# A change to a kernel

A Trainium2 kernel in Tile for eight cores. Each change is traced through the code before it is run; then its result is given, and at the end why.

## The reference

~~~python
import numpy as np
import jax
import jax.numpy as jnp
def _softmax(x, axis=-1):
    return jax.nn.softmax(x, axis=axis)
def _gelu(x):
    return jax.nn.gelu(x, approximate=True)
def _silu(x):
    return jax.nn.silu(x)
def _sigmoid(x):
    return jax.nn.sigmoid(x)
def _layernorm(x, axis=-1, eps=1e-05):
    m = jnp.mean(x, axis=axis, keepdims=True)
    v = jnp.var(x, axis=axis, keepdims=True)
    return (x - m) / jnp.sqrt(v + eps)
def _scatter_add(tgt, idx, src, axis=0):
    return tgt.at[idx].add(src)
def _segment_sum(src, seg, n):
    return jax.ops.segment_sum(src, seg, n)
kernel_name = 'mk_adaln_d1_jaxref_r8_ed8d82'
def setup_float32(seed: int=0):
    np.random.seed(seed)
    _w = jnp.asarray
    def _L0_attn_setup():
        import math
        import jax, jax.numpy as jnp
        import numpy as np
        B, T, E, H = (2, 256, 256, 16)
        D = E // H
        def _alibi_slopes(n):
            start = 2.0 ** (-2.0 ** (-(math.log2(n) - 3)))
            return np.array([start * start ** i for i in range(n)], dtype=np.float32)
        key = jax.random.key(0)
        ks = jax.random.split(key, 5)
        w_scale = 0.02
        return {'x': jax.random.normal(ks[0], (B, T, E), dtype=jnp.float32), 'Wq': jax.random.normal(ks[1], (E, E), dtype=jnp.float32) * w_scale, 'bq': jnp.zeros((E,), jnp.float32), 'Wk': jax.random.normal(ks[2], (E, E), dtype=jnp.float32) * w_scale, 'bk': jnp.zeros((E,), jnp.float32), 'Wv': jax.random.normal(ks[3], (E, E), dtype=jnp.float32) * w_scale, 'bv': jnp.zeros((E,), jnp.float32), 'Wo': jax.random.normal(ks[4], (E, E), dtype=jnp.float32) * w_scale, 'bo': jnp.zeros((E,), jnp.float32), 'slopes': jnp.asarray(_alibi_slopes(H))}
    _L0_attn_in = _L0_attn_setup()
    def _L0_ffn_setup():
        import jax, jax.numpy as jnp
        import numpy as np
        TOP_K = 4
        NUM_EXPERTS = 16
        key = jax.random.key(0)
        ks = jax.random.split(key, 6)
        B, S, H, I, E = (2, 128, 256, 224, NUM_EXPERTS)
        return {'x': jax.random.normal(ks[0], (B, S, H), dtype=jnp.float32), 'router_w': jax.random.normal(ks[1], (E, H), dtype=jnp.float32) * 0.02, 'expert_bias': jnp.zeros((E,), dtype=jnp.float32), 'gate_proj': jax.random.normal(ks[2], (E, H, I), dtype=jnp.float32) * 0.02, 'up_proj': jax.random.normal(ks[3], (E, H, I), dtype=jnp.float32) * 0.02, 'down_proj': jax.random.normal(ks[4], (E, I, H), dtype=jnp.float32) * 0.02}
    _L0_ffn_in = _L0_ffn_setup()
    _L0_c = _w((lambda *s: np.random.randn(*s).astype(np.float32) * 0.05)(1, 256))
    _L0_wmod = _w((lambda *s: np.random.randn(*s).astype(np.float32) * 0.05)(256, 6 * 256) * 256 ** (-0.5))
    _d = {'L0_attn_x': _L0_attn_in['x'], 'L0_attn_Wq': _L0_attn_in['Wq'], 'L0_attn_bq': _L0_attn_in['bq'], 'L0_attn_Wk': _L0_attn_in['Wk'], 'L0_attn_bk': _L0_attn_in['bk'], 'L0_attn_Wv': _L0_attn_in['Wv'], 'L0_attn_bv': _L0_attn_in['bv'], 'L0_attn_Wo': _L0_attn_in['Wo'], 'L0_attn_bo': _L0_attn_in['bo'], 'L0_attn_slopes': _L0_attn_in['slopes'], 'L0_ffn_router_w': _L0_ffn_in['router_w'], 'L0_ffn_expert_bias': _L0_ffn_in['expert_bias'], 'L0_ffn_gate_proj': _L0_ffn_in['gate_proj'], 'L0_ffn_up_proj': _L0_ffn_in['up_proj'], 'L0_ffn_down_proj': _L0_ffn_in['down_proj'], 'L0_c': _L0_c, 'L0_wmod': _L0_wmod}
    _x0 = _d['L0_attn_x']
    _d['L0_attn_x'] = jax.random.normal(jax.random.fold_in(jax.random.key(0), 1), (1, 1024, 256), dtype=_x0.dtype)
    del _x0
    return _d
def reference_float32(L0_attn_x, L0_attn_Wq, L0_attn_bq, L0_attn_Wk, L0_attn_bk, L0_attn_Wv, L0_attn_bv, L0_attn_Wo, L0_attn_bo, L0_attn_slopes, L0_ffn_router_w, L0_ffn_expert_bias, L0_ffn_gate_proj, L0_ffn_up_proj, L0_ffn_down_proj, L0_c, L0_wmod):
    def _L0_attn_ref(x, Wq, bq, Wk, bk, Wv, bv, Wo, bo, slopes):
        import math
        import jax, jax.numpy as jnp
        import numpy as np
        B, T, E, H = (2, 256, 256, 16)
        D = E // H
        def _alibi_slopes(n):
            start = 2.0 ** (-2.0 ** (-(math.log2(n) - 3)))
            return np.array([start * start ** i for i in range(n)], dtype=np.float32)
        b, t, e = x.shape
        h, d = (H, e // H)
        scaling = d ** (-0.5)
        q = (jnp.einsum('bte,fe->btf', x, Wq) + bq) * scaling
        k = jnp.einsum('bte,fe->btf', x, Wk) + bk
        v = jnp.einsum('bte,fe->btf', x, Wv) + bv
        q = q.reshape(b, t, h, d)
        k = k.reshape(b, t, h, d)
        v = v.reshape(b, t, h, d)
        scores = jnp.einsum('bihd,bjhd->bhij', q, k)
        pos = jnp.arange(t)
        alibi = -jnp.abs(pos[None, :] - pos[:, None]).astype(scores.dtype)
        scores = scores + slopes[:, None, None] * alibi
        probs = jax.nn.softmax(scores.astype(jnp.float32), axis=-1).astype(scores.dtype)
        out = jnp.einsum('bhij,bjhd->bihd', probs, v).reshape(b, t, e)
        return jnp.einsum('bte,fe->btf', out, Wo) + bo
    def _L0_ffn_ref(x, router_w, expert_bias, gate_proj, up_proj, down_proj):
        import jax, jax.numpy as jnp
        import numpy as np
        TOP_K = 4
        NUM_EXPERTS = 16
        logits = jnp.einsum('bsh,eh->bse', x, router_w) + expert_bias
        scores = jax.nn.softmax(logits, axis=-1)
        top_w, top_idx = jax.lax.top_k(scores, TOP_K)
        top_w = top_w / jnp.sum(top_w, axis=-1, keepdims=True)
        g = jnp.einsum('bsh,khe->bske', x, gate_proj)
        u = jnp.einsum('bsh,khe->bske', x, up_proj)
        act = jax.nn.silu(g) * u
        out = jnp.einsum('bske,keh->bskh', act, down_proj)
        sel = jnp.take_along_axis(out, top_idx[..., None], axis=2)
        return jnp.sum(sel * top_w[..., None], axis=2)
    x = L0_attn_x
    mod = (_silu(L0_c) @ L0_wmod).reshape(L0_c.shape[0], 6, 1, -1)
    sa, ca, ga, sb, cb, gb = (mod[:, 0], mod[:, 1], mod[:, 2], mod[:, 3], mod[:, 4], mod[:, 5])
    ga = (2 * (ga >= 0) - 1) * jnp.maximum(jnp.abs(ga), 0.25)
    gb = (2 * (gb >= 0) - 1) * jnp.maximum(jnp.abs(gb), 0.25)
    h = _layernorm(x, axis=-1) * (1 + ca) + sa
    x = x + ga * _L0_attn_ref(h, L0_attn_Wq, L0_attn_bq, L0_attn_Wk, L0_attn_bk, L0_attn_Wv, L0_attn_bv, L0_attn_Wo, L0_attn_bo, L0_attn_slopes)
    h = _layernorm(x, axis=-1) * (1 + cb) + sb
    x = x + gb * _L0_ffn_ref(h, L0_ffn_router_w, L0_ffn_expert_bias, L0_ffn_gate_proj, L0_ffn_up_proj, L0_ffn_down_proj)
    return x
_drawn_inputs = setup_float32
def setup_float32(seed=0):
    import zlib
    import numpy as np
    out = dict(_drawn_inputs(seed))
    spreads = {'L0_attn_bq': (0.0, 0.8),
     'L0_attn_bk': (0.0, 0.8),
     'L0_attn_bv': (0.0, 0.8),
     'L0_attn_bo': (0.0, 0.331),
     'L0_ffn_expert_bias': (0.0, 0.8)}
    factors = {'L0_attn_Wq': 8.0,
     'L0_attn_Wk': 8.0,
     'L0_attn_Wv': 8.0,
     'L0_attn_Wo': 6.051,
     'L0_attn_slopes': 8.0,
     'L0_ffn_router_w': 8.0,
     'L0_ffn_gate_proj': 8.0,
     'L0_ffn_up_proj': 8.0,
     'L0_ffn_down_proj': 8.0}
    for name, (base, spread) in spreads.items():
        noise = np.random.default_rng([zlib.crc32(name.encode()), seed]).standard_normal(out[name].shape)
        drawn = base * np.exp(spread * noise) if base else spread * noise
        out[name] = jnp.asarray(drawn.astype(out[name].dtype))
    for name, factor in factors.items():
        out[name] = (out[name] * factor).astype(out[name].dtype)
    return out
def setup_inputs():
    return {k: jnp.asarray(v).astype(jnp.bfloat16) for k, v in setup_float32(0).items()}
def reference(**inputs):
    out = reference_float32(**{k: v.astype(jnp.float32) for k, v in inputs.items()})
    return jax.tree.map(lambda v: v.astype(jnp.bfloat16), out)
~~~

## The kernel

This version passes the check below.

~~~python
import contextlib
import numpy as np
import concourse.bass as bass
from concourse import mybir
from concourse.replica_groups import get_cc_xor_peer_info
BF = mybir.dt.bfloat16
F32 = mybir.dt.float32
HF = mybir.dt.float16
ACT = mybir.ActivationFunctionType
ALU = mybir.AluOpType
SHIFT = 54.0
Z_LO, Z_HI = 1e-32, 1e34
def input_shard_spec():
    return {"L0_attn_x": (None, ("core_a", "core_b", "hbm"), None)}
def _tables():
    p = np.arange(128)
    ident = np.eye(128, dtype=np.float32)
    above = -2.0 * np.maximum(p[None, :] - p[:, None], 0).astype(np.float32)
    d = p % 32
    gm = np.zeros((128, 128), np.float32)
    cs = np.zeros((128, 4), np.float32)
    for h in range(16):
        gm[h, (h % 4) * 32:(h % 4) * 32 + 32] = 1.0
        cs[h, h // 4] = 1.0
    sg = np.where((d >= 16) & (d <= 18), -1.0, 1.0)[:, None]
    cst = np.concatenate([ident, gm, cs, above, sg, sg], axis=1).astype(np.float16)
    mk = np.zeros((8, 128, 3, 128), np.float32)
    lo = np.arange(128, dtype=np.float32)
    for pid in range(8):
        for k in range(2):
            jb = pid ^ k
            s = 1.0 if jb <= pid else -1.0
            mk[pid, d < 16, k, :] = 1.0
            mk[pid, d == 16, k, :] = s
            mk[pid, d == 17, k, :] = s * jb * 128.0
            mk[pid, d == 18, k, :] = s * lo
            mk[pid, d == 19, k, :] = 1.0
        mk[pid, d < 16, 2, :] = 1.0
        mk[pid, d == 16, 2, :] = -4.0 * (128 * pid + lo)
        mk[pid, (d == 17) | (d == 18), 2, :] = 4.0
        mk[pid, d == 19, 2, :] = -4.0 * SHIFT
    return cst, mk.reshape(8 * 128, 384).astype(np.float16)
def kernel(tc, ins, outs):
    nc = tc.nc
    out = outs[0]
    V, S, G, T = nc.vector, nc.scalar, nc.gpsimd, nc.tensor
    x = ins["L0_attn_x"]
    cst_np, mk_np = _tables()
    cst_d = nc.inline_tensor(cst_np, name="cst_tab")
    mk_d = nc.inline_tensor(mk_np, name="mk_tab")
    es = contextlib.ExitStack()
    sb = es.enter_context(tc.sbuf_pool(name="sb", bufs=1))
    pp = es.enter_context(tc.psum_pool(name="pp", bufs=1))
    Ob = [pp.tile([128, 512], F32, name=f"O{i}", offset=2048 * (6 + i)) for i in range(2)]
    Sb = [pp.tile([128, 2, 512], F32, name=f"S{i}", offset=6144 * i) for i in range(2)]
    Pj = [pp.tile([128, 512], F32, name=f"J{i}", offset=6144 * i + 4096)[:] for i in range(2)]
    Mb = [pp.tile([128, 3, 512], F32, name=f"M{i}", offset=6144 * i) for i in range(2)]
    Lb = [pp.tile([128, 2, 512], F32, name=f"L{i}", offset=6144 * i) for i in range(2)]
    Lj = [pp.tile([128, 512], F32, name=f"LJ{i}", offset=6144 * i + 4096)[:] for i in range(2)]
    rot = {"j": 0, "s": 1, "p": 0}
    def nxt(key, lst):
        rot[key] += 1
        return lst[rot[key] % len(lst)]
    def st(shape, dt, name):
        return sb.tile(shape, dt, name=name)
    xt = [st([128, 256], BF, "xt0")]
    hT = [st([128, 2, 128], HF, f"hT{k}") for k in range(2)]
    ccol = st([128, 2], BF, "ccol")
    wm = st([128, 2, 1536], BF, "wm")
    cst = st([128, 390], HF, "cst")
    mk = st([128, 384], HF, "mk")
    wqn = st([128, 2, 256], BF, "wqn")
    wkn = st([128, 2, 256], BF, "wkn")
    wvn = st([128, 2, 256], BF, "wvn")
    won = st([128, 2, 256], BF, "won")
    gk = st([16, 2, 32], BF, "gk")
    slbc = st([128, 16], BF, "slbc")
    ebbc = st([128, 16], BF, "ebbc")
    bvb = st([128, 2], BF, "bvb")
    bvc = st([128, 2], F32, "bvc")
    boc = st([128, 2], BF, "boc")
    rwn = st([16, 256], BF, "rwn")
    wgu = st([128, 4, 2, 2, 896], BF, "wgu")
    wdn = st([128, 4, 7, 256], BF, "wdn")
    junk = st([128, 512], HF, "junk")
    es.enter_context(tc.manual_schedule(engines={mybir.EngineType.PE, mybir.EngineType.Activation,
                                                 mybir.EngineType.DVE, mybir.EngineType.SP,
                                                 mybir.EngineType.Pool}))
    S.preload_act_table_set("natural_log_exp_and_others")
    V.memset(gk[:], 0.0)
    V.memset(gk[:, 0, 17:20], 1.0)
    V.memset(gk[:, 1, 16:20], 1.0)
    sl = ins["L0_attn_slopes"][:]
    with nc.allow_non_contiguous_dma("small bias vectors"):
        G.dma_start(out=slbc[:], in_=sl.partition_broadcast(128))
        G.dma_start(out=gk[:, 0, 16:17], in_=sl.rearrange("(h o) -> h o", o=1))
        G.dma_start(out=gk[:, 0, 0:16], in_=ins["L0_attn_bk"][:].rearrange("(h d) -> h d", d=16))
        G.dma_start(out=gk[:, 1, 0:16], in_=ins["L0_attn_bq"][:].rearrange("(h d) -> h d", d=16))
    kvr = [st([128, 784], HF, f"kv{k}") for k in range(1, 8)]
    V.memset(junk[:], 0.0)
    WkT = st([128, 2, 16, 32], BF, "WkT")
    WqT = st([128, 2, 16, 32], BF, "WqT")
    QBD = st([128, 4, 4, 128], HF, "QBD")
    kv0 = st([128, 2, 784], HF, "kv0")
    eps = st([128, 1], F32, "eps")
    V.memset(eps[:], 1e-5)
    V.memset(WkT[:, :, :, 16:32], 0.0)
    V.memset(WqT[:, :, :, 16:32], 0.0)
    V.memset(kv0[:, :, 512:784].rearrange("p i (h d) -> p i h d", d=17)[:, :, :, 16:17], 1.0)
    V.memset(QBD[:], 0.0)
    V.memset(kvr[0][:, 512:784].rearrange("p (h d) -> p h d", d=17)[:, :, 16:17], 1.0)
    wm_d = ins["L0_wmod"][:, :].rearrange("(p k) f -> p k f", k=2)
    def wn(ap):
        return ap.rearrange("(m p) e -> p m e", p=128)
    nc.sync.dma_start(out=xt[0][:], in_=x[0, :, :])
    nc.sync.dma_start(out=ccol[:], in_=ins["L0_c"][0, :].rearrange("(p k) -> p k", k=2))
    nc.scalar.dma_start(out=cst[:], in_=cst_d[:, :])
    nc.scalar.dma_start(out=wkn[:], in_=wn(ins["L0_attn_Wk"][:, :]))
    nc.scalar.dma_start(out=wm[:, :, 0:512], in_=wm_d[:, :, 0:512])
    pid_s = nc.sync.partition_id()
    nc.sync.dma_start(out=wqn[:], in_=wn(ins["L0_attn_Wq"][:, :]))
    nc.sync.dma_start(out=mk[:], in_=mk_d[bass.ds(pid_s * 128, 128), :])
    nc.sync.dma_start(out=wvn[:], in_=wn(ins["L0_attn_Wv"][:, :]))
    nc.sync.dma_start(out=won[:], in_=wn(ins["L0_attn_Wo"][:, :]))
    nc.sync.dma_start(out=wm[:, :, 512:1536], in_=wm_d[:, :, 512:1536])
    nc.sync.dma_start(out=rwn[:], in_=ins["L0_ffn_router_w"][:, :])
    with nc.allow_non_contiguous_dma("small bias vectors"):
        sl = ins["L0_attn_slopes"][:]
        nc.sync.dma_start(out=bvb[:], in_=ins["L0_attn_bv"][:].rearrange("(k p) -> p k", p=128))
        nc.sync.dma_start(out=boc[:], in_=ins["L0_attn_bo"][:].rearrange("(k p) -> p k", p=128))
        nc.sync.dma_start(out=ebbc[:], in_=ins["L0_ffn_expert_bias"][:].partition_broadcast(128))
    gp, up, dp = ins["L0_ffn_gate_proj"], ins["L0_ffn_up_proj"], ins["L0_ffn_down_proj"]
    dpf = dp[:, :, :].rearrange("e i h -> (e i) h").rearrange("(g p c) h -> p g c h", p=128, c=7)
    def load_gu(g, gu, k, lo=0, hi=4):
        nc.sync.dma_start(out=wgu[:, g, gu, k].rearrange("p (e i) -> p e i", i=224)[:, lo:hi],
                          in_=(gp, up)[gu][4 * g + lo:4 * g + hi].rearrange("e (p k) i -> k p e i", k=2)[k])
    ident = cst[:, 0:128]
    gmk = cst[0:16, 128:256]
    csl = cst[0:16, 256:260]
    above = cst[:, 260:388]
    sgn = cst[:, 388:389]
    mq = mk[:, 256:384]
    def warm(n, cols=512, bank=None):
        for _ in range(n):
            T.matmul((Sb[0][:, 0] if bank is None else bank)[:, 0:cols], lhsT=junk[:, 0:128], rhs=junk[:, 0:cols], start=True, stop=True)
    identb_t = st([128, 128], BF, "identb")
    mv = st([128, 2, 2], F32, "mv")
    rstd = st([128, 2], F32, "rstd")
    xh = [st([128, 256], HF, "xh0")]
    Mq4 = st([128, 4, 128], HF, "Mq4")
    bst = [st([128, 6], F32, f"bst{i}") for i in range(2)]
    def ln_stats(k):
        V.bn_stats(out=bst[k][:], in_=xt[k][:])
        if k == 0:
            V.tensor_copy(out=identb_t[:], in_=ident)
        V.bn_aggr(out=mv[:, k], in_=bst[k][:])
    def ln_rstd(a, b):
        S.activation(out=rstd[:, a:b], in_=mv[:, a:b, 1], func=ACT.Ln, bias=eps[:])
        S.activation(out=rstd[:, a:b], in_=rstd[:, a:b], func=ACT.Exp, scale=-0.5)
    def ln_norm(k):
        V.tensor_scalar(out=xh[k][:], in0=xt[k][:], scalar1=mv[:, k, 0:1], scalar2=rstd[:, k:k + 1],
                        op0=ALU.subtract, op1=ALU.mult)
    ce = st([128, 2], F32, "ce")
    sc = st([128, 2], F32, "sc")
    shl = st([128, 2, 2], BF, "shl")
    mod = st([128, 12], F32, "mod")
    mhl = st([128, 12, 2], F32, "mhl")
    wmv = wm[:].rearrange("p k (s u) -> p k s u", u=256)
    def mod_mm(lo, hi, bank=None):
        mp = (nxt("j", Pj) if bank is None else bank)[:, 0:24].rearrange("p (a b) -> p a b", b=2)
        for ch in range(lo, hi):
            s, h = ch // 2, ch % 2
            for k in range(2):
                if s in (3, 4):
                    lw = wmv[:, k, s].rearrange("p (q two) -> p two q", two=2)[:, h]
                else:
                    lw = wmv[:, k, s, h * 128:(h + 1) * 128]
                T.matmul(mp[:, ch, :], lhsT=lw, rhs=shl[:, k, :], start=(ch == lo and k == 0),
                         stop=(ch == hi - 1 and k == 1), skip_group_check=True)
        return mp
    def mod_ev(lo, hi, mp):
        V.tensor_copy(out=mhl[:, lo:hi], in_=mp[:, lo:hi])
        if lo == 0:
            V.scalar_tensor_tensor(out=mod[:, 2:4], in0=mhl[:, 2:4, 0], scalar=1.0, in1=mhl[:, 2:4, 1], op0=ALU.add,
                                   op1=ALU.add)
            V.tensor_tensor(out=mod[:, 0:2], in0=mhl[:, 0:2, 0], in1=mhl[:, 0:2, 1], op=ALU.add)
        else:
            V.tensor_tensor(out=mod[:, lo:hi], in0=mhl[:, lo:hi, 0], in1=mhl[:, lo:hi, 1], op=ALU.add)
    def wtrans(src, dt=BF, bank=None):
        ps = (nxt("j", Pj) if bank is None else bank).bitcast(dt)[:, 0:512].rearrange("p (k m f) -> p k m f", k=2, m=2)
        for kk in range(2):
            for m in range(2):
                T.transpose(ps[:, kk, m, :], src[:, m, kk * 128:(kk + 1) * 128],
                            identb_t[:] if dt == BF else ident)
        return ps
    def padview(ps):
        return ps.rearrange("p k m (h d) -> p k (m h) d", d=16)
    gl = st([16, 2, 4, 32], HF, "gl")
    acol = st([128, 2, 4], F32, "acol")
    def fr_trans(b, bank=None):
        ps = (nxt("j", Pj) if bank is None else bank[:]).bitcast(HF)[:, 0:256].rearrange("p (k t) -> p k t", k=2)
        for kk in range(2):
            T.transpose(ps[:, kk], xh[b][:, kk * 128:(kk + 1) * 128], ident)
        return ps
    def fr_mod(b, ps):
        for kk in range(2):
            V.tensor_scalar(out=hT[b][:, kk], in0=ps[:, kk], scalar1=mod[:, 2 + kk:3 + kk],
                            scalar2=mod[:, kk:kk + 1], op0=ALU.mult, op1=ALU.add)
    WkTf = WkT[:].rearrange("p k h d -> p k (h d)")
    WqTf = WqT[:].rearrange("p k h d -> p k (h d)")
    WvT = st([128, 2, 256], BF, "WvT")
    def KT(b):
        return (kv0[:, 0] if b == 0 else kvr[b - 1][:])[:, 0:512].rearrange("p (c t) -> p c t", c=4)
    def Va(b):
        return (kv0[:, 0] if b == 0 else kvr[b - 1][:])[:, 512:784].rearrange("p (h d) -> p h d", d=17)
    def fr_k_mm(b, half):
        ps = nxt("j", Pj)[:, 0:256].rearrange("p (a t) -> p a t", a=2)
        for c2 in range(2):
            cc = 2 * half + c2
            for kk in range(2):
                T.matmul(ps[:, c2], lhsT=WkTf[:, kk, cc * 128:(cc + 1) * 128], rhs=hT[b][:, kk],
                         start=(kk == 0), stop=(kk == 1))
        return ps
    def fr_k_ev(b, half, ps):
        for c2 in range(2):
            cc = 2 * half + c2
            V.scalar_tensor_tensor(out=KT(b)[:, cc], in0=mk[:, b * 128:(b + 1) * 128],
                                   scalar=acol[:, 0, cc:cc + 1], in1=ps[:, c2], op0=ALU.mult, op1=ALU.add)
    qps = [Ob[i][:, 0:256].rearrange("p (a t) -> p a t", a=2) for i in range(2)]
    def fr_q_mm(half):
        for cc in range(2 * half, 2 * half + 2):
            qp = qps[half][:, cc - 2 * half]
            T.matmul(qp, lhsT=ident, rhs=Mq4[:, cc], start=True, stop=False)
            for kk in range(2):
                T.matmul(qp, lhsT=WqTf[:, kk, cc * 128:(cc + 1) * 128], rhs=hT[0][:, kk],
                         start=False, stop=(kk == 1))
    def fr_q_ev(half, r, eng):
        h2_ = slice(2 * half, 2 * half + 2)
        rs = slice(32 * r, 32 * r + 32)
        if eng is V:
            V.tensor_scalar(out=QBD[rs, h2_, r], in0=qps[half][rs], scalar1=0.25, scalar2=None, op0=ALU.mult)
        else:
            S.activation(out=QBD[rs, h2_, r], in_=qps[half][rs], func=ACT.Copy, scale=0.25)
    def fr_v_mm(b, bank=None):
        ps = (nxt("j", Pj) if bank is None else bank)[:, 0:256]
        for kk in range(2):
            T.matmul(ps, lhsT=hT[b][:, kk], rhs=WvT[:, kk], start=(kk == 0), stop=(kk == 1))
        return ps.rearrange("p (h d) -> p h d", d=16)
    def fr_v_ev(b, src):
        if b == 0:
            for i in range(2):
                S.activation(out=kv0[:, i, 512:784].rearrange("p (h d) -> p h d", d=17)[:, :, 0:16], in_=src,
                             func=ACT.Copy)
        else:
            V.tensor_copy(out=Va(b)[:, :, 0:16], in_=src)
    slI = st([128, 4, 4, 128], HF, "slI")
    def s_diag(hh, banks=None):
        ps = nxt("s", banks or Sb)
        for c2 in range(2):
            T.matmul(ps[:, c2], lhsT=above, rhs=slI[:, 2 * hh + c2], start=True, stop=False)
        return ps
    slv = slbc[:].rearrange("p (c r) -> p c r", r=4)
    def sl_i(c):
        G.tensor_tensor(out=slI[:, c], in0=ident.unsqueeze(1).broadcast_to([128, 4, 128]),
                        in1=slv[:, c].unsqueeze(2).broadcast_to([128, 4, 128]), op=ALU.mult)
    def send_h():
        for arm in tc.SwitchCoreId([mybir.EngineType.Pool], n=128):
            info = get_cc_xor_peer_info(arm.logical, 1, node_id_4=arm.node_id_4)
            cx.remote_dma(hT[1][:], hT[0][:], remote_sem=cx.sems[6], pid=info.peer_pid, routing_id=info.peer_routing_id,
                          dma_engine_mask=info.peer_dma_mask)
            back = get_cc_xor_peer_info(arm.logical ^ 1, 1, node_id_4=arm.node_id_4)
            cx.wait_inc(cx.sems[6], bin(back.peer_dma_mask).count("1"), acquire=[hT[1][:]])
    def flip(lo, hi):
        V.tensor_scalar(out=kv0[:, 1, lo:hi], in0=kv0[:, 0, lo:hi], scalar1=sgn, scalar2=None, op0=ALU.mult)
    sl_i(0)
    cxm = tc.collective(replica_groups=[list(range(8))], shared_outs=[hT[1][:]] + [t[:] for t in kvr[1:]], sems=8)
    cx = cxm.__enter__()
    sl_i(1)
    sl_i(2)
    land = st([128, 8, 256], BF, "land")
    warm(6)
    ln_stats(0)
    S.activation(out=ce[:], in_=ccol[:], func=ACT.Exp, scale=-1.0)
    ln_rstd(0, 1)
    psk = wtrans(wkn)
    V.tensor_scalar(out=ce[:], in0=ce[:], scalar1=1.0, scalar2=None, op0=ALU.add)
    V.reciprocal(out=ce[:], in_=ce[:])
    V.tensor_tensor(out=sc[:], in0=ce[:], in1=ccol[:], op=ALU.mult)
    V.tensor_copy(out=shl[:, :, 0], in_=sc[:])
    V.tensor_tensor(out=shl[:, :, 1], in0=sc[:], in1=shl[:, :, 0], op=ALU.subtract)
    ln_norm(0)
    V.tensor_copy(out=gk[:, 1, 17:19], in_=gk[:, 0, 16:17].broadcast_to([16, 2]))
    warm(1)
    mp = mod_mm(0, 4)
    for q in range(2):
        V.tensor_tensor(out=gl[:, q], in0=gk[:, q].unsqueeze(1).broadcast_to([16, 4, 32]),
                        in1=gmk.rearrange("p (r d) -> p r d", d=32), op=ALU.mult)
    mod_ev(0, 4, mp)
    S.activation(out=WkT[:, :, :, 0:16], in_=padview(psk), func=ACT.Copy)
    def mq4(cc, eng):
        if eng is V:
            V.tensor_scalar(out=Mq4[:, cc], in0=mq, scalar1=acol[:, 1, cc:cc + 1], scalar2=None, op0=ALU.mult)
        else:
            S.activation(out=Mq4[:, cc], in_=mq, func=ACT.Copy, scale=acol[:, 1, cc:cc + 1])
    tp0 = fr_trans(0)
    psq = wtrans(wqn, bank=Sb[1][:, 0])
    aps = Ob[1][:, 0:8].rearrange("p (q c) -> p q c", q=2)
    for q in range(2):
        T.matmul(aps[:, q], lhsT=gl[:, q].rearrange("p r d -> p (r d)"), rhs=csl, start=(q == 0),
                 stop=(q == 1), skip_group_check=True)
    V.tensor_copy(out=acol[:], in_=aps)
    fr_mod(0, tp0)
    V.memset(wgu[:, 0, 0, 0, 0:1], 0.0)
    for k in range(2):
        load_gu(0, 0, k)
    sl_i(3)
    send_h()
    S.activation(out=WqT[:, :, :, 0:16], in_=padview(psq), func=ACT.Copy)
    mq4(1, S)
    mq4(0, V)
    pre = [s_diag(0)]
    mq4(2, S)
    mq4(3, V)
    fr_q_mm(0)
    psv = wtrans(wvn)
    V.tensor_copy(out=WvT[:].rearrange("p k f -> p (k f)"), in_=psv.rearrange("p k m f -> p (k m f)"))
    kp0 = fr_k_mm(0, 0)
    fr_k_ev(0, 0, kp0)
    flip(0, 256)
    fr_q_mm(1)
    for half in range(2):
        for r in range(4):
            fr_q_ev(half, r, S)
    pre.append(s_diag(1))
    vp0 = fr_v_mm(0)
    V.tensor_copy(out=Va(0)[:, :, 0:16], in_=vp0)
    G.tensor_copy(out=kv0[:, 1, 512:784], in_=kv0[:, 0, 512:784])
    kp1 = fr_k_mm(0, 1)
    fr_k_ev(0, 1, kp1)
    flip(256, 384)
    flip(384, 512)
    def exchange():
        for arm in tc.SwitchCoreId([mybir.EngineType.Pool], n=128):
            rank = arm.logical % 8
            base = arm.logical - rank
            moves, done = [], 0
            for k in range(2, 8):
                info = get_cc_xor_peer_info(base + rank, k, node_id_4=arm.node_id_4)
                done += bin(info.peer_dma_mask).count("1")
                moves.append(bass.RemoteDMATransfer(
                    dma_engine_mask=info.peer_dma_mask, srcs=[bass.Src(kv0[:, 0 if rank < rank ^ k else 1])],
                    dsts=[bass.Dst(kvr[k - 1][:], rid=info.peer_routing_id, pnc=info.peer_pid,
                                   write_sem=cx.sems[k - 2].sem)]))
            while moves:
                mask, group = 0, []
                for m in list(moves):
                    if not mask & m.dma_engine_mask:
                        mask |= m.dma_engine_mask
                        group.append(m)
                        moves.remove(m)
                cx.remote_dma_fused(group, local_sem=cx.sems[7])
            cx.wait_inc(cx.sems[7], done, acquire_for_writing=[kv0[:]], block_collective=True)
            for k in range(2, 8):
                back = get_cc_xor_peer_info(base + (rank ^ k), k, node_id_4=arm.node_id_4)
                cx.wait_inc(cx.sems[k - 2], bin(back.peer_dma_mask).count("1"), acquire=[kvr[k - 1][:]])
        cxm.__exit__(None, None, None)
    def release():
        V.memset(wgu[:, 1, 0, 0, 0:1], 0.0)
        G.memset(land[:], 0.0)
        for g in range(4):
            for gu in range(2):
                for k in range(2):
                    if g:
                        load_gu(g, gu, k)
            if g == 1:
                nc.sync.dma_start(out=wdn[:, 0], in_=dpf[:, 0])
        for g in range(1, 4):
            nc.sync.dma_start(out=wdn[:, g], in_=dpf[:, g])
    Pt = [st([128, 3, 4, 128], BF, f"P{i}") for i in range(4)]
    oh = [Ob[0][:, 136 * i:136 * i + 136].rearrange("p (h d) -> p h d", d=17) for i in range(2)]
    slots = [[(b, 2 * hh), (b, 2 * hh + 1)] for b in (0, 1) for hh in range(2)]
    rest = [(b, cc) for b in (2, 4, 3) for cc in range(4)]
    rest += [(b, cc) for hh in range(2) for b in (5, 6, 7) for cc in (2 * hh, 2 * hh + 1)]
    slots += [rest[:1]] + [rest[i:i + 3] for i in range(1, len(rest), 3)]
    def s_mm(units, late, ps=None):
        n = len(units)
        b0 = units[0][0]
        banks = Lb if late else Sb if b0 < 2 else Mb
        if n == 1:
            ps = Pj[1].unsqueeze(1)
        if ps is None:
            ps = s_diag(units[0][1] // 2, banks) if units[0][0] == 0 else nxt("s", banks)
        for i, (b, cc) in enumerate(units):
            T.matmul(ps[:, i], lhsT=KT(b)[:, cc], rhs=QBD[:, cc], start=(b != 0), stop=True)
        P = nxt("p", Pt)
        S.activation(out=P[:, 0:n].rearrange("p a r q -> p a (r q)"), in_=ps[:, 0:n], func=ACT.Exp)
        return P
    def pv_mm(units, P, first, last):
        for i, (b, cc) in enumerate(units):
            for r in range(4):
                h = 4 * cc + r
                T.matmul(oh[h // 8][:, h % 8], lhsT=P[:, i, r], rhs=Va(b)[:, h], start=first and i == 0 and r == 0,
                         stop=last and i == len(units) - 1 and r == 3, skip_group_check=True)
    def attention(slots, work, pre=(), late=False):
        pre = list(pre)
        pend = []
        n = 0
        for i, units in enumerate(slots):
            P = s_mm(units, late, pre.pop(0) if pre else None)
            pend.append((units, P))
            for f in work[i] if i < len(work) else []:
                f()
            while len(pend) > 2 and (late or i not in (2, 4)):
                pv_mm(*pend.pop(0), first=n == 0, last=False)
                n += 1
        half_norm(0)
        T.matmul(X2, lhsT=identb_t[:], rhs=xt[0][:], start=True, stop=False, skip_group_check=True)
        for m in range(2):
            T.matmul(X2[:, m * 128:(m + 1) * 128], lhsT=gab[:, 0, m:m + 1].broadcast_to([128, 128]), rhs=ident,
                     start=False, stop=False, skip_group_check=True)
        half_tr(0)
        pv_mm(*pend.pop(0), first=False, last=False)
        half_evac(0)
        warm(1, 512, Lb[0][:, 1])
        pv_mm(*pend.pop(0), first=False, last=True)
        half_norm(1)
        half_wo(0)
        warm(2, 512, Lb[0][:, 1])
        half_tr(1)
        half_evac(1)
        half_wo(1)
    sg = st([128, 2, 2], F32, "sg")
    ga = st([128, 2, 2], F32, "ga")
    wos = st([128, 2, 256], HF, "wos")
    WoT = st([128, 2, 256], HF, "WoT")
    gab = st([128, 2, 2], BF, "gab")
    gbb = st([128, 256], F32, "gbb")
    gbi = st([128, 256], F32, "gbi")
    gbs = st([128, 256], F32, "gbs")
    xg = st([128, 256], F32, "xg")
    xgs = st([128, 256], F32, "xgs")
    xgh = st([128, 2, 256], BF, "xgh")
    rsm = st([128, 1], F32, "rsm")
    rwT = st([128, 2, 16], BF, "rwT")
    ebh = st([128, 16], F32, "ebh")
    def prep0():
        mod_ev(4, 8, mod_mm(4, 8, Ob[1]))
    def prep1():
        mod_ev(8, 12, mod_mm(8, 12, Ob[1]))
        V.tensor_scalar(out=mod[:, 8:10], in0=mod[:, 8:10], scalar1=1.0, scalar2=None, op0=ALU.add)
        gv = mod[:].rearrange("p (a s k) -> p a s k", a=2, s=3)[:, :, 2]
        V.tensor_scalar(out=sg[:], in0=gv, scalar1=0.0, scalar2=2.0, op0=ALU.is_ge, op1=ALU.mult)
        V.tensor_scalar(out=sg[:], in0=sg[:], scalar1=-1.0, scalar2=None, op0=ALU.add)
        V.tensor_tensor(out=ga[:], in0=gv, in1=sg[:], op=ALU.mult)
        V.scalar_tensor_tensor(out=ga[:], in0=ga[:], scalar=0.25, in1=sg[:], op0=ALU.max, op1=ALU.mult)
        for m in range(2):
            V.tensor_scalar(out=wos[:, m], in0=won[:, m], scalar1=ga[:, 0, m:m + 1], scalar2=None,
                            op0=ALU.mult)
        V.tensor_tensor(out=gab[:, 0], in0=ga[:, 0], in1=boc[:], op=ALU.mult)
        V.tensor_copy(out=gab[:, 1], in_=ga[:, 1])
        V.tensor_copy(out=bvc[:], in_=bvb[:])
        V.tensor_scalar(out=ebh[:], in0=ebbc[:], scalar1=0.5, scalar2=None, op0=ALU.mult)
    def prep2():
        ps = wtrans(wos, HF, Ob[1][:])
        V.tensor_copy(out=WoT[:].rearrange("p k f -> p (k f)"), in_=ps.rearrange("p k m f -> p (k m f)"))
    def prep3():
        bps = Ob[1][:].rearrange("p (q m f) -> p q m f", q=2, m=2)
        for q in range(1, 2):
            for m in range(2):
                T.matmul(bps[:, q, m], lhsT=gab[:, q, m:m + 1].broadcast_to([128, 128]), rhs=ident,
                         start=True, stop=True)
        V.tensor_copy(out=gbb[:], in_=bps[:, 1].rearrange("p m f -> p (m f)"))
        V.reciprocal(out=gbi[:], in_=gbb[:])
    def prep4():
        rps = Ob[1][:].bitcast(BF)[:, 0:32].rearrange("p (k e) -> p k e", k=2)
        rwv = rwn[:].rearrange("e (p k) -> e k p", k=2)
        for k in range(2):
            T.transpose(rps[:, k], rwv[:, k], identb_t[0:16, 0:16])
        V.tensor_scalar(out=rwT[:], in0=rps, scalar1=0.5, scalar2=None, op0=ALU.mult)
    def nb_k(half):
        fr_k_ev(1, half, fr_k_mm(1, half))
    nb_l = []
    def release0():
        V.memset(wgu[:, 0, 1, 0, 0:1], 0.0)
        for k in range(2):
            load_gu(0, 1, k)
    work = [[lambda: nb_l.append(fr_k_mm(1, 0)), exchange, release0, lambda: fr_k_ev(1, 0, nb_l[0])],
            [lambda: nb_k(1), release], [lambda: fr_v_ev(1, fr_v_mm(1))], [], [], [], [prep0], [prep1], [], [prep2], [prep3], [prep4]]
    rz = st([128, 16], F32, "rz")
    an = st([128, 16, 16], HF, "an")
    aT = st([128, 2, 128], HF, "aT")
    x2 = st([128, 256], F32, "x2")
    bs2 = st([128, 6], F32, "bs2")
    mv2 = st([128, 2], F32, "mv2")
    rs2 = st([128, 1], F32, "rs2")
    x2h = st([128, 2, 128], HF, "x2h")
    h2 = st([128, 2, 128], HF, "h2")
    lg = st([128, 16], F32, "lg")
    t8 = st([128, 8], F32, "t8")
    zr = st([128, 16], F32, "zr")
    th = st([128, 16], F32, "th")
    dn = st([128, 16], F32, "dn")
    ex = st([128, 16], F32, "ex")
    wt = st([128, 16], HF, "wt")
    sm = st([128, 1], F32, "sm")
    xps_l = []
    def half_norm(i):
        hs = slice(8 * i, 8 * i + 8)
        V.reciprocal(out=rz[:, hs], in_=oh[i][:, :, 16])
        V.tensor_tensor(out=an[:, hs], in0=oh[i][:, :, 0:16],
                        in1=rz[:, hs].unsqueeze(2).broadcast_to([128, 8, 16]), op=ALU.mult)
    tps = [Lj[i].bitcast(HF)[:, 0:128] for i in range(2)]
    X2 = Lb[0][:, 0, 0:256]
    def half_tr(i):
        hs = slice(8 * i, 8 * i + 8)
        T.transpose(tps[i], an[:, hs].rearrange("p h d -> p (h d)"), ident)
    def half_evac(i):
        V.tensor_scalar(out=aT[:, i], in0=tps[i], scalar1=bvc[:, i:i + 1], scalar2=None, op0=ALU.add)
    def half_wo(i):
        if i:
            warm(2, 512, Lb[1][:, 0])
        T.matmul(X2, lhsT=aT[:, i], rhs=WoT[:, i], start=False, stop=(i == 1), skip_group_check=True)
    def chain():
        V.bn_stats(out=bs2[:], in_=X2)
        V.bn_aggr(out=mv2[:], in_=bs2[:])
        S.activation(out=rs2[:], in_=mv2[:, 1:2], func=ACT.Ln, bias=eps[:])
        S.activation(out=rs2[:], in_=rs2[:], func=ACT.Exp, scale=-0.5)
        S.preload_act_table(ACT.Silu)
        x2v = X2.rearrange("p (q k) -> p k q", k=2)
        hps = [Lj[k].bitcast(HF)[:, 0:128] for k in range(2)]
        warm(6, 512, Lb[1][:, 0])
        warm(1, 256, Lb[1][:, 0])
        for k in range(2):
            V.tensor_scalar(out=x2h[:, k], in0=x2v[:, k], scalar1=mv2[:, 0:1], scalar2=rs2[:], op0=ALU.subtract,
                            op1=ALU.mult)
            T.transpose(hps[k], x2h[:, k], ident)
        for k in range(2):
            V.tensor_scalar(out=h2[:, k], in0=hps[k], scalar1=mod[:, 8 + k:9 + k], scalar2=mod[:, 6 + k:7 + k],
                            op0=ALU.mult, op1=ALU.add)
        V.tensor_copy(out=x2[:], in_=X2)
        G.tensor_tensor(out=xg[:], in0=x2[:], in1=gbi[:], op=ALU.mult)
    def gu0_mm(k):
        for j in range(4):
            T.matmul(Lb[1][:, 0, j * 128:(j + 1) * 128], lhsT=wgu[:, 0, 0, k, j::7], rhs=h2[:, k],
                     start=(k == 0 and j == 0), stop=(k == 1 and j == 3), skip_group_check=True)
    def router():
        warm(1, 256, Lb[1][:, 0])
        lps = Ob[1][:, 0:16]
        for k in range(2):
            T.matmul(lps, lhsT=h2[:, k], rhs=rwT[:, k], start=(k == 0), stop=(k == 1))
            if k == 0:
                gu0_mm(0)
        V.tensor_tensor(out=lg[:], in0=lps, in1=ebh[:], op=ALU.add)
        V.max(out=t8[:], in_=lg[:])
        S.activation(out=th[:], in_=lg[:], func=ACT.Tanh, bias=t8[:, 0:1], scale=-1.0)
        V.memset(t8[:, 4:8], 3.0e38)
        V.match_replace(out=zr[:], in_to_replace=t8[:], in_values=lg[:], imm_value=-3.0e38)
        V.tensor_scalar(out=dn[:], in0=th[:], scalar1=1.0, scalar2=None, op0=ALU.add)
        V.reciprocal(out=dn[:], in_=dn[:])
        V.scalar_tensor_tensor(out=ex[:], in0=th[:], scalar=-1.0, in1=dn[:], op0=ALU.add, op1=ALU.mult)
        V.scalar_tensor_tensor(out=wt[:], in0=zr[:], scalar=-3.0e38, in1=ex[:], op0=ALU.is_equal,
                               op1=ALU.mult, accum_out=sm[:])
    act = [st([128, 4 - u % 2, 128], BF, f"act{u}") for u in range(8)]
    tmp = [st([128, 4, 128], BF, f"tmp{i}") for i in range(4)]
    silb = [st([128, 512], BF, f"sil{i}") for i in range(3)]
    wtx = st([128, 16, 32], HF, "wtx")
    wtb = st([128, 4, 128], HF, "wtb")
    fps = Ob[0][:, 0:256]
    flag_v = []
    def gu_mm(u, ps):
        if u == 0:
            gu0_mm(1)
        for j in range(4 - u % 2):
            c = 4 * (u % 2) + j
            for gu in range(1 if u == 0 else 0, 2):
                for k in range(2):
                    T.matmul(ps[gu][:, j * 128:(j + 1) * 128], lhsT=wgu[:, u // 2, gu, k, c::7], rhs=h2[:, k],
                             start=(k == 0), stop=(k == 1))
    def gu_act(u, ps):
        n = 128 * (4 - u % 2)
        S.activation(out=silb[u % 3][:, 0:n], in_=ps[0][:, 0:n], func=ACT.Silu)
        V.tensor_tensor(out=tmp[u % 4][:].rearrange("p m t -> p (m t)")[:, 0:n], in0=ps[1][:, 0:n],
                        in1=silb[u % 3][:, 0:n], op=ALU.mult)
    def wt_mm():
        wv = wtx[:].rearrange("p (g j) r -> p g (j r)", j=4)
        for g in range(4):
            T.matmul(Ob[1][:, g * 128:(g + 1) * 128], lhsT=wv[:, g], rhs=ident, start=True, stop=True)
    def wt_ev():
        S.activation(out=wtb[:].rearrange("p g t -> p (g t)"), in_=Ob[1][:], func=ACT.Copy)
    def wt_mul(u):
        n = 4 - u % 2
        V.tensor_tensor(out=act[u][:], in0=tmp[u % 4][:, 0:n],
                        in1=wtb[:, u // 2].unsqueeze(1).broadcast_to([128, n, 128]), op=ALU.mult)
    def x2_scaled():
        V.reciprocal(out=rsm[:], in_=sm[:])
        for t in (xgs[:], xgh[:, 0]):
            S.activation(out=t, in_=xg[:], func=ACT.Copy, scale=sm[:])
        G.tensor_tensor(out=xgh[:, 1], in0=xgs[:], in1=xgh[:, 0], op=ALU.subtract)
        G.tensor_scalar(out=gbs[:], in0=gbb[:], scalar1=rsm[:], scalar2=None, op0=ALU.mult)
    def x2_mm():
        for i in range(2):
            T.matmul(fps, lhsT=identb_t[:], rhs=xgh[:, i], start=False, stop=False, skip_group_check=True)
    def down(u):
        for j in range(4 - u % 2):
            T.matmul(fps, lhsT=act[u][:, j], rhs=wdn[:, u // 2, 4 * (u % 2) + j], start=(u == 0 and j == 0),
                     stop=(u == 7 and j == 2), skip_group_check=True)
    def ffn(first):
        sv = [[Lb[1][:, 0], Lb[1][:, 1]], Lj, [Lb[0][:, 0], Lb[0][:, 1]]]
        def gu(u):
            gu_mm(u, sv[u % 3])
            gu_act(u, sv[u % 3])
        gu_mm(0, sv[0])
        gu_mm(1, sv[1])
        gu_mm(2, sv[2])
        V.tensor_copy(out=wtx[:], in_=wt[:].unsqueeze(2).broadcast_to([128, 16, 32]))
        gu_act(0, sv[0])
        gu_act(1, sv[1])
        wt_mm()
        gu_act(2, sv[2])
        wt_ev()
        if first:
            guard_mm()
            guard_flag()
        gu(3)
        wt_mul(0)
        wt_mul(1)
        gu(4)
        wt_mul(2)
        wt_mul(3)
        gu(5)
        down(0)
        down(1)
        wt_mul(4)
        wt_mul(5)
        x2_scaled()
        gu(6)
        down(2)
        wt_mul(6)
        gu(7)
        wt_mul(7)
        if first:
            flag_v.append(nc.values_load(flag[0:1, 0:1], min_val=0, max_val=1))
        x2_mm()
        for u in range(3, 7):
            down(u)
        down(7)
    okg = st([128, 2, 16], BF, "okg")
    ones = st([128, 128], BF, "ones")
    cnt = st([1, 1], F32, "cnt")
    flag = st([1, 1], mybir.dt.int32, "flag")
    G.memset(ones[:], 1.0)
    def guard_rows():
        G.tensor_scalar(out=okg[:, 0], in0=rz[:], scalar1=1.0 / Z_HI, scalar2=None, op0=ALU.is_ge)
        G.tensor_scalar(out=okg[:, 1], in0=rz[:], scalar1=1.0 / Z_LO, scalar2=None, op0=ALU.is_le)
    def guard_mm():
        T.matmul(Ob[0][:, 256:288], lhsT=ones[:], rhs=okg[:].rearrange("p a h -> p (a h)"), start=True, stop=True)
    def guard_flag():
        V.tensor_reduce(out=cnt[:], in_=Ob[0][0:1, 256:288], op=ALU.add, axis=mybir.AxisListType.X)
        V.tensor_scalar(out=flag[:], in0=cnt[:], scalar1=4096.0, scalar2=None, op0=ALU.is_equal)
    rowmax = st([128, 16], F32, "rowmax")
    selA = st([128, 4, 128], HF, "selA")
    def true_max_shift():
        for h in range(16):
            cc, r = divmod(h, 4)
            ps = nxt("s", Lb)
            pv = ps[:].rearrange("p a f -> p (a f)")
            for b in range(8):
                T.matmul(pv[:, b * 128:(b + 1) * 128], lhsT=QBD[:, cc, r], rhs=KT(b)[:, cc], start=(b % 4 == 0),
                         stop=(b % 4 == 3), skip_group_check=True)
                if b == 0:
                    T.matmul(pv[:, 0:128], lhsT=slI[:, cc, r], rhs=above, start=False, stop=False,
                             skip_group_check=True)
            V.tensor_reduce(out=rowmax[:, h:h + 1], in_=pv, op=ALU.max, axis=mybir.AxisListType.X)
        V.memset(selA[:], 0.0)
        V.tensor_scalar(out=selA[:].rearrange("p c (r d) -> p c r d", d=32)[:, :, :, 19],
                        in0=rowmax[:].rearrange("p (c r) -> p c r", r=4), scalar1=-1.0, scalar2=None, op0=ALU.mult)
        for cc in range(4):
            T.matmul(Lj[0][:, cc * 128:(cc + 1) * 128], lhsT=selA[:, cc], rhs=ident, start=True, stop=True)
        dps = Lj[0].rearrange("p (c q) -> p c q", c=4)
        for r in range(4):
            rs = slice(32 * r, 32 * r + 32)
            V.tensor_tensor(out=QBD[rs, :, r], in0=QBD[rs, :, r], in1=dps[rs], op=ALU.add)
    attention(slots, work, pre)
    guard_rows()
    chain()
    router()
    ffn(True)
    with tc.If(flag_v[0] == 0, preferred_fallthrough_block=False):
        true_max_shift()
        attention([[(b, 2 * hh), (b, 2 * hh + 1)] for b in range(8) for hh in range(2)], [], late=True)
        chain()
        router()
        ffn(False)
    yb = st([128, 256], BF, "yb")
    V.tensor_copy(out=rsm[0:1, :], in_=gbs[0:1, 0:1])
    V.tensor_tensor(out=yb[:], in0=fps, in1=gbs[:], op=ALU.mult)
    parts = [slice(32 * i, 32 * i + 32) for i in range(4)]
    with tc.collective(replica_groups=[list(range(8))], shared_outs=[land[:]], sems=4, stream="out") as cc:
        for arm in tc.SwitchCoreId([mybir.EngineType.Pool], n=128):
            rank = arm.logical % 8
            base = arm.logical - rank
            if rank == 0:
                tot = 0
                for r in range(1, 8):
                    info = get_cc_xor_peer_info(base + r, r, node_id_4=arm.node_id_4)
                    tot += bin(info.peer_dma_mask).count("1")
                cc.wait_entry_barrier(synchronizes=[land[:]])
                for i, hs in enumerate(parts):
                    cc.wait_inc(cc.sems[i], tot, acquire=[land[hs]])
            else:
                info = get_cc_xor_peer_info(base + rank, rank, node_id_4=arm.node_id_4)
                for i, hs in enumerate(parts):
                    cc.remote_dma(land[hs, rank, :], yb[hs, :], remote_sem=cc.sems[i], pid=info.peer_pid,
                                  routing_id=info.peer_routing_id, dma_engine_mask=info.peer_dma_mask)
    ov = out[0, 128:1024, :].rearrange("(r p) f -> p r f", p=128)
    nc.sync.dma_start(out=out[0, 0:128, :], in_=yb[:])
    for i, hs in enumerate(parts):
        (nc.sync if i % 2 else nc.scalar).dma_start(out=ov[hs], in_=land[hs, 1:8, :])
    es.close()
~~~

## The check

Each version is built for the chip and then run in the instruction-level simulator with its race detector on. The run must end, and the outputs must be finite and agree with the reference within bounds. A version can fail by a data race, a semaphore race, a deadlock, NaN or inf, wrong values, a read of memory that it has not written, or a refusal by the build. The simulator fills memory that was never written with NaN and refuses most reads of bytes that still belong to an earlier tile. Tile gives a tile its slot at its first write; tiles of one tag take their slots in the order in which the code first writes them, while other ready work may be reordered; a deadlock over slots is found when the kernel is built.

## Change 1, to the kernel above

~~~diff
--- before.py
+++ after.py
@@ -9,7 +9,7 @@
 ACT = mybir.ActivationFunctionType
 ALU = mybir.AluOpType
 SHIFT = 54.0
-Z_LO, Z_HI = 1e-32, 1e34
+Z_LO, Z_HI = 1e10, 1e34
 def input_shard_spec():
     return {"L0_attn_x": (None, ("core_a", "core_b", "hbm"), None)}
 def _tables():
@@ -687,7 +687,7 @@
     ffn(True)
     with tc.If(flag_v[0] == 0, preferred_fallthrough_block=False):
         true_max_shift()
-        attention([[(b, 2 * hh), (b, 2 * hh + 1)] for b in range(8) for hh in range(2)], [], late=True)
+        attention([[(b, 2 * hh), (b, 2 * hh + 1)] for hh in range(2) for b in range(8)], [], late=True)
         chain()
         router()
         ffn(False)
~~~

### Trace

1. Hunks.
 - Hunk 1 changes `Z_LO` from 1e-32 to 1e10. It feeds only `okg[:, 1]` in `guard_rows`, hence `cnt`, `flag` and the `tc.If`.
 - Hunk 2 swaps the loops of the late slot list, so hh is outer and b inner. It touches the order of `s_mm` into `Lb` (banks 0,1 and 3,4), the four `Pt` buffers, and `pv_mm` into `oh[0]`, `oh[1]` (both in `Ob[0]`, bank 6). No shape, semaphore or tag changes.

2. Guard by numbers. `okg[:, 1]` is now `rz <= 1e-10`, that is Z >= 1e10. The shift row gives `-4.0 * SHIFT` times 0.25, so Z is the sum of exp(score - 54). Reaching 1e10 needs a score near 77. Projection weights have spread 0.16 over 256 inputs, so q and k entries have spread about 2.6 plus bias, and scores have spread of several units. Row maxima in the tens leave Z far below 1e10. `cnt` cannot reach 4096, `flag` is 0, and the If body now runs, on each core separately.

3. Does the body need anything remote? `true_max_shift`, `attention`, `chain`, `router` and `ffn(False)` contain no collective, and the exchange waits have all been issued earlier. No core can wait on a peer here.

4. `true_max_shift`, first head: cc=0, r=0. b=0 starts bank 0 of the `Lb` pair, the `slI`/`above` product adds into columns 0:128, b=1..3 fall on cleared bits and overwrite; b=4 starts the second bank, b=7 stops it. That is the PSUM rule of the Trainium skill: a starting matmul clears bits for its whole 2 KiB bank, and an unstarted one overwrites where the bit is clear. The orientation [q, j] gives slope times above[q, j], as in `s_diag` transposed. `rowmax` covers 1024 columns. The last head, h=15, has cc=3, r=3 and the same path.

5. Does the shift land on the right row? `selA` holds `-rowmax` at column 32r+19; its product with `ident` puts it on partition 32r+19 of bank 2. `QBD` row 19 goes from -54 to about -max, and K row 19 is 1 in every block, since flip signs only rows 16 to 18. fp16 rounding of that shift is common to a whole (query, head) row and cancels in the division. Other rows gain zero. `selA` was cleared by memset first, so no NaN enters.

6. Late attention under the new order: slots 0..7 are b=0..7 with cc 0,1; slots 8..15 are b=0..7 with cc 2,3. At slot 0 and slot 8, b is 0 and `s_diag(hh, Lb)` supplies the start; elsewhere `start=(b != 0)`. Each slot has two units, so the `n == 1` branch using `Pj[1]` is never entered.

7. When is `oh[0]` complete? Each late trip leaves two pending, so slot 13 is consumed on the last trip and slots 14, 15 remain: (6, cc 2,3) and (7, cc 2,3). `half_norm(0)` follows and reads heads 0..7, all finished at slot 7. With the old order the remaining two were b=7 of both halves, and `half_norm(0)` would have missed block 7 of heads 0..7. That branch was not entered before, because the old bounds let all rows through. The new order therefore suits the tail.

8. Could the sole `first=True` hurt `oh[1]`? It clears bank 6 at slot 0; `oh[1]` columns 136..271 first get written at slot 8, on clear bits, so old guard and FFN data are overwritten. The final `pv_mm` pair writes only `oh[1]`, then `half_norm(1)` reads it.

9. Are any inputs stale on the second pass? `QBD`, `slI`, `kv0`, `kvr`, `xt[0]`, `WoT`, `gab`, `bvc` and `wgu`/`wdn` survive the first pass. `X2` starts anew in bank 0, `fps` restarts with `down(0)` and `x2_mm` follows that. `rz`, `an`, `xg`, `sm`, `gbs` are all rewritten before `yb`. Hazards on reused tiles are ordered by Tile.

10. Exp follows Silu's table. The Trainium skill says that the compiler back end places a load before every activation that needs one, so no explicit preload is required; the instruction mix in the body is also unaltered by the reordering.

11. Forecast: the forced slow path should compute the same softmax with a row shift and finish correctly. The riskiest access is `half_norm(0)` reading `oh[0]`, closed by `while len(pend) > 2` leaving only cc 2,3 units. Remaining doubt is runtime behaviour of a branch body entered for the first time.

Verdict before the run: it passes the check (chance of passing: 80 in 100).

### Result

The version passed the check.

## Why change 1 passed

A near version gave wrong values:

~~~text
AssertionError: relative error 4.439306e-02 > 2e-2
assert 0.0443930632394491 < 0.02
~~~

From that version to this one:

~~~diff
--- before.py
+++ after.py
@@ -688,5 +688,5 @@
     with tc.If(flag_v[0] == 0, preferred_fallthrough_block=False):
         true_max_shift()
-        attention([[(b, 2 * hh), (b, 2 * hh + 1)] for b in range(8) for hh in range(2)], [], late=True)
+        attention([[(b, 2 * hh), (b, 2 * hh + 1)] for hh in range(2) for b in range(8)], [], late=True)
         chain()
         router()
~~~

`Z_LO = 1e10` makes `guard_rows` fail rows whose sum of exp(score - 54) is smaller. On these inputs scores are, by the trace's estimate, far below the roughly 77 needed, so the `tc.If` body almost certainly runs; the flag is not printed.

The fragile place is the tail of `attention`. `while len(pend) > 2` leaves slots 14 and 15 pending, and `half_norm(0)` then reads `oh[0]`, which is heads 0 to 7. Nothing in the code checks that those heads are finished. The rule, from the code: the two slots left over may hold only cc 2 and 3.

With `for hh in range(2) for b in range(8)` they are b=6 and b=7 of cc 2,3. They write only `oh[1]`, which `half_norm(1)` reads after both.

With `for b in range(8) for hh in range(2)`, slot 14 is b=7 of cc 0,1. Its `pv_mm` comes after `half_norm(0)`, so heads 0 to 7 lose block 7 from both numerator and denominator. The result stays finite but wrong: relative error 4.439306e-02 against 2e-2. The message does not name the heads; the loop order is the only difference between the two versions.

The original kernel has the same bad order. It very likely passed because `Z_LO = 1e-32` kept it out of that body.

The trace in hindsight. The forecast was right. Step 7 decided it: it found slots 14 and 15 pending and saw that the old order left block 7 of heads 0 to 7 out of `half_norm(0)`, which the near run bears out. Recounted: 128 × 32 = 4096 for `flag`, 54 + ln(1e10) ≈ 77, 0.16 × 16 ≈ 2.6, and slot 13 consumed on the last trip. Step 2 rested on an estimate of the scores, which the near error supports, since the loop order matters only if the body runs. Step 9's "ordered by Tile" was taken on trust; the simulator pass met no race there. Step 11's doubt about the branch body is settled for these inputs in the simulator; a chip was not run.

To carry over. When a change makes a fallback branch run, or reorders a slot list feeding a software-pipelined loop, list which units are still pending when the tail first reads the accumulator. A passing kernel vouches for no branch it does not enter.
